# A change to a kernel

A Trainium2 kernel in Tile for eight cores. Each change is traced through the code before it is run; then its result is given, and at the end why.

## The inputs

From the reference program:

~~~python
kernel_name = 'mk_adaln_d1_jaxref_r4_270ce2'
~~~

The reference program's inputs, by name, type and shape, before any split over the cores:

~~~text
L0_attn_x: bfloat16 [16, 512, 256]
L0_attn_Wq: bfloat16 [256, 256]
L0_attn_bq: bfloat16 [256]
L0_attn_Wk: bfloat16 [256, 256]
L0_attn_bk: bfloat16 [256]
L0_attn_Wv: bfloat16 [256, 256]
L0_attn_bv: bfloat16 [256]
L0_attn_Wpos: bfloat16 [256, 256]
L0_attn_bpos: bfloat16 [256]
L0_attn_Wo: bfloat16 [256, 256]
L0_attn_bo: bfloat16 [256]
L0_ffn_router_w: bfloat16 [16, 256]
L0_ffn_router_b: bfloat16 [16]
L0_ffn_w1: bfloat16 [1024, 256]
L0_ffn_b1: bfloat16 [1024]
L0_ffn_w2: bfloat16 [256, 1024]
L0_ffn_b2: bfloat16 [256]
L0_c: bfloat16 [16, 256]
L0_wmod: bfloat16 [256, 1536]
~~~

## The kernel

This version passes the check below. Lines that stand in the diff are not repeated here, as marked.

~~~python
# ... lines 1 to 3 stand in the diff
from concourse import bass, mybir
from concourse.kernels.custom_comms.operand import get_peer_info
from concourse.libnrt import PhysicalAddress, logical_to_physical_core_id
AF = mybir.ActivationFunctionType
ALU = mybir.AluOpType
BF = mybir.dt.bfloat16
F32 = mybir.dt.float32
AXES = ("core_a", "core_b", "hbm")
B, T, D, H, DH = 2, 512, 256, 16, 16
NF = 55
BIG = 1.0e30
def input_shard_spec():
    return {"L0_attn_x": (AXES, None, None), "L0_c": (AXES, None)}
def _tables():
    w = 1 / 10000.0 ** (2 * np.arange(128) / 256)
    nk = 40
    n = NF - nk
    u = (np.arange(n) + 0.5) / (n - 0.5)
    th = np.concatenate([w[:nk], w[nk] * np.sin(u * np.pi * 0.3) / np.sin(np.pi * 0.3)])
    t = np.arange(T)
    def fit(fn):
        basis, target = fn(np.outer(th, t)), fn(np.outer(w, t))
        a = np.vstack([basis.T, np.eye(NF) * 1e-6])
        r = np.vstack([target.T, np.zeros((NF, 128))])
        sol = np.linalg.lstsq(a, r, rcond=None)[0].T
        assert abs(sol @ basis - target).max() < 1e-6
        return sol
    cc, cs = fit(np.cos), fit(np.sin)
    c, s = np.cos(np.outer(th, t)), np.sin(np.outer(th, t))
    TC = np.zeros((128, T))
    TS = np.zeros((128, T))
    BAS = np.zeros((128, T))
    TC[:NF], TC[NF : 2 * NF], TC[112:] = c, c, 1.0
    TS[:NF], TS[NF : 2 * NF] = s, s
    BAS[:NF], BAS[NF : 2 * NF], BAS[2 * NF] = c, s, 1.0
    CM = np.zeros((256, 2, 128))
    CM[1::2, 0, :NF] = cc
    CM[0::2, 0, NF : 2 * NF] = -cs
# ... lines 42 to 55 stand in the diff
    return cast(first), cast(second), cast(EX[:16].reshape(16, 1024))
def kernel(tc, ins, outs):
    nc = tc.nc
    PE, V, S, G = nc.tensor, nc.vector, nc.scalar, nc.gpsimd
    out = outs[0]
    x = ins["L0_attn_x"]
    first, second, ex = _tables()
    first_d = nc.inline_tensor(first, name="tab_first")
    second_d = nc.inline_tensor(second, name="tab_second")
    ex_d = nc.inline_tensor(ex, name="tab_ex")
    with (
        tc.sbuf_pool(name="cst", bufs=1) as cp,
        tc.sbuf_pool(name="wrk", bufs=2) as wp,
# ... lines 69 to 79 stand in the diff
    nc.scalar.dma_start(out=c_sb[:], in_=ins["L0_c"][:, :])
# ... lines 81 to 87 stand in the diff
    IC = cst1[:, 640:896]
    def loadw(key, eng):
        w = ins[key]
        n = w.shape[1]
# ... lines 92 to 145 stand in the diff
        for i in range(2):
            for dc in range(2):
                for k in range(2):
                    col = (idx + i) * 256 + dc * 128
                    PE.matmul(ps[:, i, dc, :], lhsT=wmod[:, k, col : col + 128], rhs=cT[:, k, :], start=k == 0, stop=k == 1)
# ... lines 151 to 157 stand in the diff
        for i in range(n):
            V.bn_stats(out=st[:, i, :], in_=src[:, i, :])
        for i in range(n):
            V.bn_aggr(out=mv[:, i, :], in_=st[:, i, :])
# ... lines 162 to 343 stand in the diff
            V.reciprocal(out=rc[:], in_=av[:, :, :, 16])
            V.tensor_tensor(
                out=Ot[u][:, :, o * 128 : o * 128 + 128].rearrange("p q (h d) -> p q h d", d=16), in0=av[:, :, :, 0:16],
                in1=bc(rc[:].unsqueeze(3), [128, 2, 8, 16]), op=ALU.mult,
# ... lines 348 to 361 stand in the diff
                for qt in range(2):
                    PE.transpose(ps[:, c, qt * 128 : qt * 128 + 128], Ot[u][:, qt, c * 128 : c * 128 + 128], ident)
            V.tensor_copy(out=OT[:], in_=ps[:])
        def s1():
# ... lines 366 to 407 stand in the diff
                m = 2 * mp + i
# ... lines 409 to 415 stand in the diff
        def f2():
# ... lines 417 to 427 stand in the diff
                if rank:
                    peer = get_peer_info(arm.pa, root)
                    cc.remote_dma(
                        recv[:, rank, 2 * u : 2 * u + 2, :], y[:], remote_sem=cc.sems[u], pid=peer.peer_pid,
                        routing_id=peer.peer_routing_id, dma_engine_mask=peer.peer_dma_mask,
                    )
                else:
                    nc.sync.dma_start(out=out[b].rearrange("(t p) d -> p t d", p=128)[:, q0 : q0 + 2, :], in_=y[:])
                    if u == 0:
                        cc.wait_entry_barrier(synchronizes=[recv[:]])
                    n = 0
                    for r in range(1, 8):
                        p = PhysicalAddress.from_phys(logical_to_physical_core_id(arm.logical + r))
                        n += bin(get_peer_info(p, arm.pa).peer_dma_mask).count("1")
                    cc.wait_inc(cc.sems[u], n, acquire=[recv[:, :, 2 * u : 2 * u + 2, :]])
                    for r in range(1, 8):
                        nc.sync.dma_start(
                            out=out[2 * r + b].rearrange("(t p) d -> p t d", p=128)[:, q0 : q0 + 2, :],
# ... lines 446 to 466 stand in the diff
~~~

## The check

Each version is built for the chip and then run in the instruction-level simulator with its race detector on. The run must end, and the outputs must be finite and agree with the reference within bounds. A version can fail by a data race, a semaphore race, a deadlock, NaN or inf, wrong values, a read of memory that it has not written, or a refusal by the build. The simulator fills memory that was never written with NaN and refuses most reads of bytes that still belong to an earlier tile. Tile gives a tile its slot at its first write; tiles of one tag take their slots in the order in which the code first writes them, while other ready work may be reordered; a deadlock over slots is found when the kernel is built.

## Change 1, to the kernel above

~~~diff
--- before.py
+++ after.py
@@ -1,3 +1,4 @@
+from contextlib import ExitStack
 import ml_dtypes
 import numpy as np
 import concourse.tile as tile
@@ -42,14 +43,15 @@
     CM[0::2, 1, :NF] = cs
     CM[1::2, 1, NF : 2 * NF] = cc
     IC = np.zeros((128, 2, 128))
-    for j in range(4):
-        for d in range(16):
-            IC[32 * j + d, 0, 112 + d] = 1.0
+    par = np.zeros((128, 2))
+    for p in range(128):
+        IC[p, 0, 112 + p % 16] = 1.0
+        par[p, (p // 16) % 2] = 1.0
     EX = np.zeros((128, 8, 128))
     for i in range(16):
         EX[i, i // 2, 64 * (i % 2) : 64 * (i % 2) + 64] = 1.0
     first = np.concatenate(
-        [np.eye(128), CM.reshape(2, 128, 256).transpose(1, 0, 2).reshape(128, 512), IC.reshape(128, 256)], axis=1
+        [np.eye(128), CM.reshape(2, 128, 256).transpose(1, 0, 2).reshape(128, 512), IC.reshape(128, 256), par], axis=1
     )
     second = np.concatenate([TC, TS, BAS], axis=1)
     cast = lambda a: np.ascontiguousarray(a.astype(ml_dtypes.bfloat16))
@@ -69,11 +71,13 @@
         tc.psum_pool(name="ps", bufs=1) as pp,
     ):
         recv = cp.tile([128, 8, 8, 256], BF, name="recv")
-        with tc.collective(replica_groups=[list(range(8))], shared_outs=[recv[:]], sems=4) as cc:
-            _body(tc, nc, ins, out, x, first_d, second_d, ex_d, cp, wp, pp, recv, cc)
-def _body(tc, nc, ins, out, x, first_d, second_d, ex_d, cp, wp, pp, recv, cc):
+        with ExitStack() as stack, tc.collective(replica_groups=[list(range(8))], shared_outs=[recv[:]], sems=4) as cc:
+            _body(tc, nc, ins, out, x, first_d, second_d, ex_d, cp, wp, pp, recv, cc, stack)
+def _body(tc, nc, ins, out, x, first_d, second_d, ex_d, cp, wp, pp, recv, cc, stack):
     PE, V, S, G = nc.tensor, nc.vector, nc.scalar, nc.gpsimd
     bc = lambda ap, shape: ap.broadcast_to(shape)
+    dp = tc.tile_pool(name="dram", bufs=1, space=bass.MemoryType.DRAM)
+    dp = stack.enter_context(dp)
     def work(shape, dt=F32, name="work"):
         return pp.tile(shape, dt, name=name, tag="work", bufs=3)
     c_sb = cp.tile([2, 256], BF, name="c_sb")
@@ -81,7 +85,7 @@
     xt = [cp.tile([128, 4, 256], BF, name=f"x{b}") for b in range(B)]
     xv = [x[b].rearrange("(t p) d -> p t d", p=128) for b in range(B)]
     nc.sync.dma_start(out=xt[0][:], in_=xv[0])
-    cst1 = cp.tile([128, 128 + 512 + 256], BF, name="cst1")
+    cst1 = cp.tile([128, 898], BF, name="cst1")
     nc.scalar.dma_start(out=cst1[:], in_=first_d[:, :])
     ident = cst1[:, 0:128]
     CM = cst1[:, 128:640].rearrange("p (c n) -> p c n", c=2)
@@ -92,54 +96,59 @@
         t = cp.tile([128, w.shape[0] // 128, n], BF, name=key)
         eng.dma_start(out=t[:], in_=w[:, :].rearrange("(c p) n -> p c n", p=128))
         return t
+    def loadb(key, n, eng):
+        t = cp.tile([128, n], BF, name=key)
+        eng.dma_start(out=t[:], in_=ins[key][:].partition_broadcast(128))
+        return t
     wmod_d = ins["L0_wmod"][:, :].rearrange("(c p) n -> p c n", p=128)
     wmod = cp.tile([128, 2, 1536], BF, name="wmod")
     nc.sync.dma_start(out=wmod[:, :, 0:512], in_=wmod_d[:, :, 0:512])
     wpos = loadw("L0_attn_Wpos", nc.scalar)
-    wq = loadw("L0_attn_Wq", nc.sync)
-    wk = loadw("L0_attn_Wk", nc.scalar)
+    wk = loadw("L0_attn_Wk", nc.sync)
+    wq = loadw("L0_attn_Wq", nc.scalar)
     cst2 = cp.tile([128, 1536], BF, name="cst2")
-    nc.sync.dma_start(out=cst2[:], in_=second_d[:, :])
-    TC, TS, BAS = cst2[:, 0:512], cst2[:, 512:1024], cst2[:, 1024:1536]
+    nc.sync.dma_start(out=cst2[:, 0:1024], in_=second_d[:, 0:1024])
+    TC, TS = cst2[:, 0:512], cst2[:, 512:1024]
+    bqP = cp.tile([128, 2], BF, name="bqP")
+    with nc.allow_non_contiguous_dma("256 bias elements"):
+        nc.scalar.dma_start(out=bqP[:], in_=ins["L0_attn_bq"][:].rearrange("(c p) -> p c", p=128))
     wv = loadw("L0_attn_Wv", nc.scalar)
-    bqP = cp.tile([128, 4], BF, name="bqP")
-    V.memset(bqP[:], 0.0)
-    bq_v = ins["L0_attn_bq"][:].rearrange("(g j d) -> j d g", g=4, j=4)
-    with nc.allow_non_contiguous_dma("64 bias elements"):
-        for j in range(4):
-            nc.sync.dma_start(out=bqP[32 * j : 32 * j + 16, :], in_=bq_v[j])
-    bvB = cp.tile([128, 256], BF, name="bvB")
-    nc.scalar.dma_start(out=bvB[:], in_=ins["L0_attn_bv"][:].partition_broadcast(128))
-    nc.sync.dma_start(out=xt[1][:], in_=xv[1])
+    bvB = loadb("L0_attn_bv", 256, nc.scalar)
+    R = cp.tile([128, 16, 512], BF, name="R")
+    for q in range(4):
+        nc.sync.dma_start(
+            out=R[0:112, 4 * q : 4 * q + 4, :],
+            in_=second_d[0:112, 1024:1536].unsqueeze(1).broadcast_to([112, 4, 512]),
+        )
+        if q == 0:
+            nc.sync.dma_start(out=xt[1][:], in_=xv[1])
     wo = loadw("L0_attn_Wo", nc.sync)
     nc.sync.dma_start(out=wmod[:, :, 512:1536], in_=wmod_d[:, :, 512:1536])
     w1 = loadw("L0_ffn_w1", nc.sync)
     w2 = loadw("L0_ffn_w2", nc.sync)
     rw = cp.tile([16, 256], BF, name="rw")
     nc.sync.dma_start(out=rw[:], in_=ins["L0_ffn_router_w"][:, :])
-    EX = cp.tile([17, 1024], BF, name="EX")
+    EX = cp.tile([128, 1024], BF, name="EX")
+    G.memset(EX[:], 0.0)
     nc.sync.dma_start(out=EX[0:16, :], in_=ex_d[:, :])
     nc.sync.dma_start(out=EX[16:17, :], in_=ins["L0_ffn_b1"][:].unsqueeze(0))
-    rows = cp.tile([1, 3, 256], BF, name="rows")
-    nc.sync.dma_start(out=rows[:, 0, :], in_=ins["L0_attn_bo"][:].unsqueeze(0))
-    nc.sync.dma_start(out=rows[:, 1, :], in_=ins["L0_ffn_b2"][:].unsqueeze(0))
-    nc.sync.dma_start(out=rows[:, 2, 0:16], in_=ins["L0_ffn_router_b"][:].unsqueeze(0))
-    ones = cp.tile([1, 128], BF, name="ones")
-    V.memset(ones[:], 1.0)
+    boB = loadb("L0_attn_bo", 256, nc.sync)
+    b2B = loadb("L0_ffn_b2", 256, nc.sync)
+    rbB = loadb("L0_ffn_router_b", 16, nc.sync)
     eps = cp.tile([128, 1], F32, name="eps")
     V.memset(eps[:], 1e-5)
     S.preload_act_table_set("natural_log_exp_and_others")
-    th = cp.tile([2, 256], F32, name="th")
-    S.activation(th[:], c_sb[:], AF.Exp, scale=-1.0)
+    psc = work([128, 2, 2])
+    for k in range(2):
+        PE.matmul(psc[:, k, :], lhsT=c_sb[:, k * 128 : k * 128 + 128], rhs=ident[0:2, 0:2], start=True, stop=True)
+    cF = cp.tile([128, 2, 2], F32, name="cF")
+    th = cp.tile([128, 2, 2], F32, name="th")
+    cT = cp.tile([128, 2, 2], BF, name="cT")
+    V.tensor_copy(out=cF[:], in_=psc[:])
+    S.activation(th[:], cF[:], AF.Exp, scale=-1.0)
     V.tensor_scalar(out=th[:], in0=th[:], scalar1=1.0, scalar2=None, op0=ALU.add)
     V.reciprocal(out=th[:], in_=th[:])
-    sc = cp.tile([2, 256], BF, name="sc")
-    V.tensor_tensor(out=sc[:], in0=th[:], in1=c_sb[:], op=ALU.mult)
-    psc = work([128, 2, 2])
-    for k in range(2):
-        PE.matmul(psc[:, k, :], lhsT=sc[:, k * 128 : k * 128 + 128], rhs=ident[0:2, 0:2], start=True, stop=True)
-    cT = cp.tile([128, 2, 2], BF, name="cT")
-    V.tensor_copy(out=cT[:], in_=psc[:])
+    V.tensor_tensor(out=cT[:], in0=th[:], in1=cF[:], op=ALU.mult)
     modT = cp.tile([128, 4, 2, 2], F32, name="modT")
     def mod_cols(slot, idx):
         ps = work([128, 2, 2, 2])
@@ -151,7 +160,7 @@
         V.tensor_copy(out=modT[:, slot, :, :], in_=ps[:, 0, :, :])
         V.tensor_scalar(out=modT[:, slot + 1, :, :], in0=ps[:, 1, :, :], scalar1=1.0, scalar2=None, op0=ALU.add)
     mod_cols(0, 0)
-    def layernorm(src, n, dst, eng):
+    def layernorm(src, n, dst, engs):
         st = wp.tile([128, n, 6], F32, name="st", tag=f"st{n}")
         mv = wp.tile([128, n, 2], F32, name="mv", tag=f"mv{n}")
         rs = wp.tile([128, n], F32, name="rs", tag=f"rs{n}")
@@ -162,182 +171,178 @@
         S.activation(rs[:], mv[:, :, 1], AF.Ln, bias=eps[:])
         S.activation(rs[:], rs[:], AF.Exp, scale=-0.5)
         for i in range(n):
-            eng.tensor_scalar(
+            engs[i % len(engs)].tensor_scalar(
                 out=dst[:, i, :], in0=src[:, i, :], scalar1=mv[:, i, 0:1], scalar2=rs[:, i : i + 1],
                 op0=ALU.subtract, op1=ALU.mult,
             )
-    wqP = cp.tile([128, 2, 16, 32], BF, name="wqP")
-    wposP = cp.tile([128, 2, 16, 32], BF, name="wposP")
-    G.memset(wqP[:], 0.0)
-    G.memset(wposP[:], 0.0)
-    G.tensor_copy(out=wposP[:, :, :, 0:16], in_=wpos[:].rearrange("p c (h d) -> p c h d", d=16))
-    G.tensor_copy(out=wqP[:, :, :, 0:16], in_=wq[:].rearrange("p c (h d) -> p c h d", d=16))
-    WL = cp.tile([128, 4, 2, 128], BF, name="WL")
-    for g in range(4):
-        ps = work([128, 256])
-        for k in range(2):
-            PE.matmul(
-                ps[:], lhsT=wposP[:, k, 4 * g : 4 * g + 4, :].rearrange("p h d -> p (h d)"), rhs=CM[:, k, :],
-                start=k == 0, stop=k == 1,
-            )
-        V.tensor_tensor(out=WL[:, g, :, :].rearrange("p s n -> p (s n)"), in0=ps[:], in1=IC, op=ALU.add)
-    R = [cp.tile([128, 16, 512], BF, name=f"R{b}") for b in range(B)]
-    QT = [cp.tile([128, 4, 512], BF, name=f"QT{b}") for b in range(B)]
+    WL = cp.tile([128, 2, 2, 256], BF, name="WL")
+    WB = cp.tile([128, 2, 256], BF, name="WB")
+    parF = cp.tile([128, 2], F32, name="parF")
+    def wl():
+        V.tensor_copy(out=parF[:], in_=cst1[:, 896:898])
+        for c in range(2):
+            ps = work([128, 256])
+            for k in range(2):
+                PE.matmul(ps[:], lhsT=wpos[:, k, c * 128 : c * 128 + 128], rhs=CM[:, k, :], start=k == 0, stop=k == 1)
+            V.tensor_tensor(out=WB[:, c, :], in0=ps[:], in1=IC, op=ALU.add)
+        for c in range(2):
+            for par in range(2):
+                G.tensor_scalar(out=WL[:, par, c, :], in0=WB[:, c, :], scalar1=parF[:, par : par + 1], scalar2=None, op0=ALU.mult)
+    QT = [cp.tile([128, 2, 512], BF, name=f"QT{b}") for b in range(B)]
     KT = [cp.tile([128, 2, 512], BF, name=f"KT{b}") for b in range(B)]
     VT = [cp.tile([128, 4, 16, 17], BF, name=f"VT{b}") for b in range(B)]
     def prep(b):
         steps = []
         xn = wp.tile([128, 4, 256], BF, name="xn", tag="xn")
         hT = wp.tile([128, 2, 512], BF, name="hT", tag="hT")
-        steps.append(lambda: layernorm(xt[b], 4, xn, V))
+        steps.append(lambda: layernorm(xt[b], 4, xn, [V, G]))
         def tr(c):
             ps = work([128, 512], BF)
             for i in range(4):
                 PE.transpose(ps[:, i * 128 : i * 128 + 128], xn[:, i, c * 128 : c * 128 + 128], ident)
-            V.tensor_scalar(
-                out=hT[:, c, :], in0=ps[:], scalar1=modT[:, 1, c, b : b + 1], scalar2=modT[:, 0, c, b : b + 1],
-                op0=ALU.mult, op1=ALU.add,
-            )
-        steps += [lambda: tr(0), lambda: tr(1)]
+            sc1, sc2 = modT[:, 1, c, b : b + 1], modT[:, 0, c, b : b + 1]
+            if c == 0:
+                V.tensor_scalar(out=hT[:, c, :], in0=ps[:], scalar1=sc1, scalar2=sc2, op0=ALU.mult, op1=ALU.add)
+            else:
+                S.activation(hT[:, c, :], ps[:], AF.Identity, scale=sc1, bias=sc2)
         def kproj(c):
             ps = work([128, 512])
             for k in range(2):
                 PE.matmul(ps[:], lhsT=wk[:, k, c * 128 : c * 128 + 128], rhs=hT[:, k, :], start=k == 0, stop=k == 1)
             S.activation(KT[b][:, c, :], ps[:], AF.Copy)
-            for h in range(8):
-                eng = nc.sync
-                eng.dma_start(out=R[b][112:128, c * 8 + h, :], in_=KT[b][16 * h : 16 * h + 16, c, :])
-        def qproj(g):
+            if b == 1:
+                nc.sync.dma_start(out=kds[c][:], in_=KT[b][:, c, :])
+                return
+            h0 = 8 * c
+            if c == 0:
+                for h in range(4):
+                    (nc.sync, nc.scalar)[h % 2].dma_start(out=R[112:128, h, :], in_=KT[b][16 * h : 16 * h + 16, c, :])
+                h0 = 4
+            n = 8 * c + 8 - h0
+            kd = dp.tile([n * 16, 512], BF, name="kd", tag=f"kd{c}{b}")
+            nc.sync.dma_start(out=kd[:], in_=KT[b][128 - 16 * n : 128, c, :])
+            nc.sync.dma_start(out=R[112:128, h0 : h0 + n, :], in_=kd[:].rearrange("(h d) k -> d h k", d=16))
+        def qproj(c):
             ps = work([128, 512])
             for k in range(2):
-                PE.matmul(
-                    ps[:], lhsT=wqP[:, k, 4 * g : 4 * g + 4, :].rearrange("p h d -> p (h d)"), rhs=hT[:, k, :],
-                    start=k == 0, stop=k == 1,
-                )
-            V.tensor_scalar(out=QT[b][:, g, :], in0=ps[:], scalar1=bqF[:, g : g + 1], scalar2=None, op0=ALU.add)
+                PE.matmul(ps[:], lhsT=wq[:, k, c * 128 : c * 128 + 128], rhs=hT[:, k, :], start=k == 0, stop=k == 1)
+            if c == 0:
+                V.tensor_scalar(out=QT[b][:, c, :], in0=ps[:], scalar1=bqF[:, c : c + 1], scalar2=None, op0=ALU.add)
+            else:
+                S.activation(QT[b][:, c, :], ps[:], AF.Identity, bias=bqF[:, c : c + 1])
         def vproj(i):
-            ps = work([128, 256])
-            for k in range(2):
-                PE.matmul(ps[:], lhsT=hT[:, k, i * 128 : i * 128 + 128], rhs=wv[:, k, :], start=k == 0, stop=k == 1)
+            ps = work([128, 2, 256])
+            for ii in range(2):
+                for k in range(2):
+                    PE.matmul(ps[:, ii, :], lhsT=hT[:, k, (i + ii) * 128 : (i + ii) * 128 + 128], rhs=wv[:, k, :], start=k == 0, stop=k == 1)
             V.tensor_tensor(
-                out=VT[b][:, i, :, 0:16], in0=ps[:].rearrange("p (h d) -> p h d", d=16),
-                in1=bvB[:].rearrange("p (h d) -> p h d", d=16), op=ALU.add,
+                out=VT[b][:, i : i + 2, :, 0:16], in0=ps[:].rearrange("p t (h d) -> p t h d", d=16),
+                in1=bc(bvB[:].rearrange("p (h d) -> p h d", d=16).unsqueeze(1), [128, 2, 16, 16]), op=ALU.add,
             )
-        steps.append(lambda: kproj(0))
-        steps += [lambda g=g: qproj(g) for g in range(2)]
-        steps += [lambda i=i: vproj(i) for i in range(4)]
-        steps.append(lambda: kproj(1))
-        steps += [lambda g=g: qproj(g) for g in range(2, 4)]
-        return steps
-    bqF = cp.tile([128, 4], F32, name="bqF")
+        steps += [lambda: tr(0), lambda: tr(1), lambda: kproj(0), lambda: qproj(0)]
+        return steps, [lambda: vproj(0), lambda: vproj(2), lambda: kproj(1), lambda: qproj(1)]
+    kds = [dp.tile([128, 512], BF, name=f"kds{c}") for c in range(2)]
+    def kload(c):
+        nc.sync.dma_start(out=R[112:128, 8 * c : 8 * c + 8, :], in_=kds[c][:].rearrange("(h d) k -> d h k", d=16))
+    bqF = cp.tile([128, 2], F32, name="bqF")
     V.tensor_copy(out=bqF[:], in_=bqP[:])
     for b in range(B):
         G.memset(VT[b][:, :, :, 16:17], 1.0)
-    order = [0, 4, 1, 5, 2, 6, 3, 7, 8, 12, 9, 13, 10, 14, 11, 15]
-    for b in range(B):
-        for h in order:
-            G.tensor_copy(out=R[b][0:112, h, :], in_=BAS[0:112, :])
-        if b == 0:
-            for step in prep(0):
-                step()
+    mbs = [cp.tile([128, 2, 128], BF, name=f"mb{i}") for i in range(2)]
+    mbTs = [cp.tile([128, 256], BF, name=f"mbT{i}") for i in range(2)]
+    for i in range(2):
+        G.memset(mbs[i][:], 0.0)
+        G.memset(mbs[i][:, :, 16:17], 1.0)
+        G.memset(mbTs[i][:], 0.0)
     woG = [cp.tile([128, 2, 256], BF, name=f"woG{b}") for b in range(B)]
     w2G = [cp.tile([128, 8, 256], BF, name=f"w2G{b}") for b in range(B)]
-    boG = [cp.tile([1, 2, 256], BF, name=f"boG{b}") for b in range(B)]
+    xg = [cp.tile([128, 4, 256], F32, name=f"xg{b}") for b in range(B)]
+    b2G = [cp.tile([128, 256], F32, name=f"b2G{b}") for b in range(B)]
     w1T = cp.tile([128, 2, 1024], BF, name="w1T")
     w2T = cp.tile([128, 8, 256], BF, name="w2T")
     rwT = cp.tile([128, 2, 16], BF, name="rwT")
     cB = cp.tile([128, 2, 2, 128], BF, name="cB")
-    def gates():
-        steps = []
-        def gate(b, k, idx):
-            if idx == 2:
-                V.tensor_copy(out=cB[:, :, b, :], in_=bc(cT[:, :, b : b + 1], [128, 2, 128]))
-            ps = work([128, 256])
-            for kk in range(2):
-                PE.matmul(ps[:], lhsT=cB[:, kk, b, :], rhs=wmod[:, kk, idx * 256 : idx * 256 + 256], start=kk == 0, stop=kk == 1)
-            g0 = wp.tile([128, 256], F32, name="g0", tag="g0")
-            sg = wp.tile([128, 256], F32, name="sg", tag="sg")
-            gg = wp.tile([128, 256], BF, name="gg", tag="gg")
-            V.tensor_copy(out=g0[:], in_=ps[:])
-            G.tensor_scalar(out=sg[:], in0=g0[:], scalar1=0.0, scalar2=2.0, op0=ALU.is_ge, op1=ALU.mult)
-            G.tensor_scalar(out=sg[:], in0=sg[:], scalar1=1.0, scalar2=None, op0=ALU.subtract)
-            G.tensor_tensor(out=g0[:], in0=g0[:], in1=sg[:], op=ALU.mult)
-            G.tensor_scalar(out=g0[:], in0=g0[:], scalar1=0.25, scalar2=None, op0=ALU.max)
-            G.tensor_tensor(out=gg[:], in0=g0[:], in1=sg[:], op=ALU.mult)
-            if k == 0:
-                G.tensor_tensor(out=woG[b][:], in0=wo[:], in1=bc(gg[:].unsqueeze(1), [128, 2, 256]), op=ALU.mult)
-                G.tensor_tensor(out=boG[b][:, 0, :], in0=rows[:, 0, :], in1=gg[0:1, :], op=ALU.mult)
-            else:
-                G.tensor_tensor(out=w2G[b][:], in0=w2T[:], in1=bc(gg[:].unsqueeze(1), [128, 8, 256]), op=ALU.mult)
-                G.tensor_tensor(out=boG[b][:, 1, :], in0=rows[:, 1, :], in1=gg[0:1, :], op=ALU.mult)
-        def t1(c, half):
-            ps = work([128, 512], BF)
-            for i in range(4):
-                PE.transpose(ps[:, i * 128 : i * 128 + 128], w1[:, 4 * half + i, c * 128 : c * 128 + 128], ident)
-            V.tensor_copy(out=w1T[:, c, half * 512 : half * 512 + 512], in_=ps[:])
-        def t2(q):
-            ps = work([128, 2, 256], BF)
+    def gate(b, k, idx):
+        if idx == 2:
+            V.tensor_copy(out=cB[:, :, b, :], in_=bc(cT[:, :, b : b + 1], [128, 2, 128]))
+        ps = work([128, 256])
+        for kk in range(2):
+            PE.matmul(ps[:], lhsT=cB[:, kk, b, :], rhs=wmod[:, kk, idx * 256 : idx * 256 + 256], start=kk == 0, stop=kk == 1)
+        g0 = wp.tile([128, 256], F32, name="g0", tag="g0")
+        sg = wp.tile([128, 256], F32, name="sg", tag="sg")
+        gg = wp.tile([128, 256], BF, name="gg", tag="gg")
+        V.tensor_copy(out=g0[:], in_=ps[:])
+        V.tensor_scalar(out=sg[:], in0=g0[:], scalar1=0.0, scalar2=2.0, op0=ALU.is_ge, op1=ALU.mult)
+        V.tensor_scalar(out=sg[:], in0=sg[:], scalar1=1.0, scalar2=None, op0=ALU.subtract)
+        V.tensor_tensor(out=g0[:], in0=g0[:], in1=sg[:], op=ALU.mult)
+        V.scalar_tensor_tensor(out=gg[:], in0=g0[:], scalar=0.25, in1=sg[:], op0=ALU.max, op1=ALU.mult)
+        if k == 0:
+            G.tensor_tensor(out=woG[b][:], in0=wo[:], in1=bc(gg[:].unsqueeze(1), [128, 2, 256]), op=ALU.mult)
+            G.tensor_tensor(out=g0[:], in0=gg[:], in1=boB[:], op=ALU.mult)
+            G.tensor_tensor(out=xg[b][:], in0=xt[b][:], in1=bc(g0[:].unsqueeze(1), [128, 4, 256]), op=ALU.add)
+        else:
+            G.tensor_tensor(out=w2G[b][:], in0=w2T[:], in1=bc(gg[:].unsqueeze(1), [128, 8, 256]), op=ALU.mult)
+            G.tensor_tensor(out=b2G[b][:], in0=gg[:], in1=b2B[:], op=ALU.mult)
+    def t1(c, half):
+        ps = work([128, 512], BF)
+        for i in range(4):
+            PE.transpose(ps[:, i * 128 : i * 128 + 128], w1[:, 4 * half + i, c * 128 : c * 128 + 128], ident)
+        S.activation(w1T[:, c, half * 512 : half * 512 + 512], ps[:], AF.Copy)
+    def t2(q):
+        ps = work([128, 2, 256], BF)
+        for i in range(2):
+            for c in range(2):
+                m = 2 * q + i
+                PE.transpose(ps[:, i, c * 128 : c * 128 + 128], w2[:, c, m * 128 : m * 128 + 128], ident)
+        S.activation(w2T[:, 2 * q : 2 * q + 2, :], ps[:], AF.Copy)
+    def trw():
+        ps = work([128, 2, 16], BF)
+        for c in range(2):
+            PE.transpose(ps[:, c, :], rw[:, c * 128 : c * 128 + 128], ident[0:16, 0:16])
+        V.tensor_copy(out=rwT[:], in_=ps[:])
+    Lt = {}
+    def lbuild(u, q):
+        b, q0 = u // 2, 256 * (u % 2)
+        c = q // 2
+        L = wp.tile([128, 4, 256], BF, name="L", tag="L", bufs=2)
+        prod = []
+        for s, tab in ((0, TC), (1, TS)):
+            pst = [work([128, 2, 256]) for _ in range(2)]
+            for par in range(2):
+                for i in range(2):
+                    r = 32 * (2 * (q % 2) + i)
+                    PE.matmul(
+                        pst[i][:, par, :], lhsT=WL[r : r + 32, par, c, 128 * s : 128 * s + 128],
+                        rhs=QT[b][r : r + 32, c, q0 : q0 + 256], start=True, stop=True,
+                    )
             for i in range(2):
-                for c in range(2):
-                    m = 2 * q + i
-                    PE.transpose(ps[:, i, c * 128 : c * 128 + 128], w2[:, c, m * 128 : m * 128 + 128], ident)
-            V.tensor_copy(out=w2T[:, 2 * q : 2 * q + 2, :], in_=ps[:])
-        def tr():
-            ps = work([128, 2, 16], BF)
-            for c in range(2):
-                PE.transpose(ps[:, c, :], rw[:, c * 128 : c * 128 + 128], ident[0:16, 0:16])
-            V.tensor_copy(out=rwT[:], in_=ps[:])
-        steps.append(lambda: gate(0, 0, 2))
-        steps.append(lambda: mod_cols(2, 3))
-        steps += [lambda c=c, q=q: t1(c, q) for c in range(2) for q in range(2)]
-        steps += [lambda q=q: t2(q) for q in range(4)]
-        steps.append(tr)
-        steps.append(lambda: gate(0, 1, 5))
-        steps.append(lambda: gate(1, 0, 2))
-        steps.append(lambda: gate(1, 1, 5))
-        return steps
-    Lt = {}
-    def lbuild(u, pair):
-        b, q0 = u // 2, 256 * (u % 2)
-        h0 = order[2 * pair]
-        j, g = h0 % 4, h0 // 4
-        L = wp.tile([128, 2, 256], BF, name="L", tag="L", bufs=3)
-        ts = []
-        for s, tab in ((0, TC), (1, TS)):
-            ps = work([128, 2, 256])
-            for i in range(2):
-                PE.matmul(
-                    ps[:, i, :], lhsT=WL[32 * j : 32 * j + 16, g + i, s, :],
-                    rhs=QT[b][32 * j : 32 * j + 16, g + i, q0 : q0 + 256], start=True, stop=True,
-                )
-            t = wp.tile([128, 2, 256], BF, name=f"t{s}", tag=f"t{s}", bufs=3)
-            V.tensor_tensor(out=t[:], in0=ps[:], in1=bc(tab[:, q0 : q0 + 256].unsqueeze(1), [128, 2, 256]), op=ALU.mult)
-            ts.append(t)
-        eng = G if pair % 2 == 0 else V
-        eng.tensor_tensor(out=L[:], in0=ts[0][:], in1=ts[1][:], op=ALU.add)
-        Lt[u, pair] = L
+                t = wp.tile([128, 2, 256], BF, name=f"t{s}", tag=f"t{s}", bufs=3)
+                V.tensor_tensor(out=t[:], in0=pst[i][:], in1=bc(tab[:, q0 : q0 + 256].unsqueeze(1), [128, 2, 256]), op=ALU.mult)
+                prod.append(t)
+        for i in range(2):
+            eng = V if (u == 0 and q == 0) else G
+            eng.tensor_tensor(out=L[:, 2 * i : 2 * i + 2, :], in0=prod[i][:], in1=prod[2 + i][:], op=ALU.add)
+        Lt[u, q] = L
     avt, Ot = {}, {}
-    def heads(u, pair):
+    def head(u, h):
         b = u // 2
-        L = Lt.pop((u, pair))
-        o = pair // 4
-        if pair % 4 == 0:
+        L = Lt[u, h // 4]
+        o = h // 8
+        if h % 8 == 0:
             avt[u, o] = pp.tile([128, 2, 8, 17], F32, name="av", tag="av", bufs=1)
         av = avt[u, o]
-        for i in range(2):
-            h = order[2 * pair + i]
-            ps = pp.tile([128, 4, 256], F32, name="S", tag="S", bufs=2)
+        ps = pp.tile([128, 4, 256], F32, name="S", tag="S", bufs=2)
+        for kt in range(4):
+            PE.matmul(ps[:, kt, :], lhsT=R[:, h, kt * 128 : kt * 128 + 128], rhs=L[:, h % 4, :], start=True, stop=True)
+        P = wp.tile([128, 4, 256], BF, name="P", tag="P", bufs=4)
+        S.activation(P[:], ps[:], AF.Exp, scale=0.25)
+        for qt in range(2):
             for kt in range(4):
-                PE.matmul(ps[:, kt, :], lhsT=R[b][:, h, kt * 128 : kt * 128 + 128], rhs=L[:, i, :], start=True, stop=True)
-            P = wp.tile([128, 4, 256], BF, name="P", tag="P", bufs=4)
-            S.activation(P[:], ps[:], AF.Exp, scale=0.25)
-            for qt in range(2):
-                for kt in range(4):
-                    PE.matmul(
-                        av[:, qt, h % 8, :], lhsT=P[:, kt, qt * 128 : qt * 128 + 128], rhs=VT[b][:, kt, h, :],
-                        start=kt == 0, stop=kt == 3,
-                    )
-        if pair % 4 == 3:
+                PE.matmul(
+                    av[:, qt, h % 8, :], lhsT=P[:, kt, qt * 128 : qt * 128 + 128], rhs=VT[b][:, kt, h, :],
+                    start=kt == 0, stop=kt == 3,
+                )
+        if h % 8 == 7:
             if o == 0:
                 Ot[u] = wp.tile([128, 2, 256], BF, name="O", tag="O")
             rc = wp.tile([128, 2, 8], F32, name="rc", tag="rc")
@@ -348,14 +353,14 @@
             )
     def post(u):
         b, q0 = u // 2, 2 * (u % 2)
-        steps = []
         OT = wp.tile([128, 2, 256], BF, name="OT", tag="OT")
         x1 = wp.tile([128, 2, 256], F32, name="x1", tag="x1")
+        x1b = wp.tile([128, 2, 256], F32, name="x1b", tag="x1b")
         xn2 = wp.tile([128, 2, 256], BF, name="xn2", tag="xn2")
         h2T = wp.tile([128, 2, 256], BF, name="h2T", tag="h2T")
-        mbT = wp.tile([17, 256], BF, name="mbT", tag="mbT")
         hid = wp.tile([128, 8, 256], BF, name="hid", tag="hid")
         y = wp.tile([128, 2, 256], BF, name="y", tag="y")
+        mb, mbT = mbs[u % 2], mbTs[u % 2]
         def s0():
             ps = work([128, 2, 256], BF)
             for c in range(2):
@@ -366,42 +371,37 @@
             ps = work([128, 2, 256])
             for qt in range(2):
                 for c in range(2):
-                    PE.matmul(ps[:, qt, :], lhsT=OT[:, c, qt * 128 : qt * 128 + 128], rhs=woG[b][:, c, :], start=c == 0, stop=False)
-                PE.matmul(ps[:, qt, :], lhsT=ones[:], rhs=boG[b][:, 0, :], start=False, stop=True)
-            V.tensor_tensor(out=x1[:], in0=ps[:], in1=xt[b][:, q0 : q0 + 2, :], op=ALU.add)
-            layernorm(x1, 2, xn2, G)
+                    PE.matmul(ps[:, qt, :], lhsT=OT[:, c, qt * 128 : qt * 128 + 128], rhs=woG[b][:, c, :], start=c == 0, stop=c == 1)
+            V.tensor_tensor(out=x1[:], in0=ps[:], in1=xg[b][:, q0 : q0 + 2, :], op=ALU.add)
+            layernorm(x1, 2, xn2, [V, G])
+            G.tensor_tensor(out=x1b[:], in0=x1[:], in1=bc(b2G[b][:].unsqueeze(1), [128, 2, 256]), op=ALU.add)
         def s2():
             ps = work([128, 2, 256], BF)
             for c in range(2):
                 for qt in range(2):
                     PE.transpose(ps[:, c, qt * 128 : qt * 128 + 128], xn2[:, qt, c * 128 : c * 128 + 128], ident)
-            for c in range(2):
-                V.tensor_scalar(
-                    out=h2T[:, c, :], in0=ps[:, c, :], scalar1=modT[:, 3, c, b : b + 1], scalar2=modT[:, 2, c, b : b + 1],
-                    op0=ALU.mult, op1=ALU.add,
-                )
+            sc1, sc2 = [modT[:, 3, c, b : b + 1] for c in range(2)], [modT[:, 2, c, b : b + 1] for c in range(2)]
+            V.tensor_scalar(out=h2T[:, 0, :], in0=ps[:, 0, :], scalar1=sc1[0], scalar2=sc2[0], op0=ALU.mult, op1=ALU.add)
+            S.activation(h2T[:, 1, :], ps[:, 1, :], AF.Identity, scale=sc1[1], bias=sc2[1])
         def s3():
             ps = work([128, 2, 16])
             for qt in range(2):
                 for c in range(2):
-                    PE.matmul(ps[:, qt, :], lhsT=h2T[:, c, qt * 128 : qt * 128 + 128], rhs=rwT[:, c, :], start=c == 0, stop=False)
-                PE.matmul(ps[:, qt, :], lhsT=ones[:], rhs=rows[:, 2, 0:16], start=False, stop=True)
+                    PE.matmul(ps[:, qt, :], lhsT=h2T[:, c, qt * 128 : qt * 128 + 128], rhs=rwT[:, c, :], start=c == 0, stop=c == 1)
             lg = wp.tile([128, 2, 16], F32, name="lg", tag="lg")
             mx = wp.tile([128, 2, 8], F32, name="mx", tag="mx")
             mr = wp.tile([128, 2, 16], F32, name="mr", tag="mr")
-            mb = wp.tile([128, 2, 17], BF, name="mb", tag="mb")
-            V.tensor_copy(out=lg[:], in_=ps[:])
+            V.tensor_tensor(out=lg[:], in0=ps[:], in1=bc(rbB[:].unsqueeze(1), [128, 2, 16]), op=ALU.add)
             for qt in range(2):
                 V.max(out=mx[:, qt, :], in_=lg[:, qt, :])
             V.memset(mx[:, :, 4:8], -3.0e38)
             for qt in range(2):
                 V.match_replace(out=mr[:, qt, :], in_to_replace=mx[:, qt, :], in_values=lg[:, qt, :], imm_value=3.0e38)
-            G.memset(mb[:, :, 16:17], 1.0)
             V.tensor_scalar(out=mb[:, :, 0:16], in0=mr[:], scalar1=2.9e38, scalar2=-BIG, op0=ALU.is_lt, op1=ALU.mult)
-            pm = work([17, 256], BF)
+            pm = work([128, 256], BF)
             for qt in range(2):
                 PE.transpose(pm[:, qt * 128 : qt * 128 + 128], mb[:, qt, :], ident)
-            V.tensor_copy(out=mbT[:], in_=pm[:])
+            V.tensor_copy(out=mbT[0:17, :], in_=pm[0:17, :])
         def f1(mp):
             ps = work([128, 2, 256])
             for i in range(2):
@@ -409,7 +409,7 @@
                 for c in range(2):
                     PE.matmul(ps[:, i, :], lhsT=w1T[:, c, m * 128 : m * 128 + 128], rhs=h2T[:, c, :], start=c == 0, stop=False)
                 PE.matmul(ps[:, i, :], lhsT=EX[:, m * 128 : m * 128 + 128], rhs=mbT[:], start=False, stop=True)
-            if u == 3 and mp % 2 == 1:
+            if mp % 2 == 1:
                 S.activation(hid[:, 2 * mp : 2 * mp + 2, :], ps[:], AF.Relu)
             else:
                 V.tensor_scalar(out=hid[:, 2 * mp : 2 * mp + 2, :], in0=ps[:], scalar1=0.0, scalar2=None, op0=ALU.max)
@@ -417,11 +417,9 @@
             ps = work([128, 2, 256])
             for qt in range(2):
                 for m in range(8):
-                    PE.matmul(ps[:, qt, :], lhsT=hid[:, m, qt * 128 : qt * 128 + 128], rhs=w2G[b][:, m, :], start=m == 0, stop=False)
-                PE.matmul(ps[:, qt, :], lhsT=ones[:], rhs=boG[b][:, 1, :], start=False, stop=True)
-            V.tensor_tensor(out=y[:], in0=ps[:], in1=x1[:], op=ALU.add)
+                    PE.matmul(ps[:, qt, :], lhsT=hid[:, m, qt * 128 : qt * 128 + 128], rhs=w2G[b][:, m, :], start=m == 0, stop=m == 7)
+            V.tensor_tensor(out=y[:], in0=ps[:], in1=x1b[:], op=ALU.add)
         def send():
-            inc = None
             for arm in tc.SwitchCoreId([mybir.EngineType.Pool, mybir.EngineType.SP], n=128):
                 rank = arm.logical % 8
                 root = PhysicalAddress.from_phys(logical_to_physical_core_id(arm.logical - rank))
@@ -446,21 +444,38 @@
                             in_=recv[:, r, 2 * u : 2 * u + 2, :],
                         )
         return [s0, s1, s2, s3] + [lambda mp=mp: f1(mp) for mp in range(4)] + [f2, send]
-    side = gates() + prep(1)
+    early, later = prep(0)
+    early[0]()
+    wl()
+    for step in early[1:]:
+        step()
     lbuild(0, 0)
+    for step in later[:2]:
+        step()
+    side = later[2:] + [lambda: gate(0, 0, 2), lambda: mod_cols(2, 3), trw]
+    side += [lambda c=c, q=q: t1(c, q) for c in range(2) for q in range(2)]
+    side += [lambda q=q: t2(q) for q in range(4)]
+    side += [lambda: gate(0, 1, 5)]
+    p1a, p1b = prep(1)
+    extra = {0: p1a + p1b, 1: [lambda: gate(1, 0, 2), lambda: gate(1, 1, 5)], 2: [], 3: []}
     pending = side
     for u in range(4):
-        n = len(pending)
-        done = 0
-        for pair in range(8):
-            nu, npair = (u, pair + 1) if pair < 7 else (u + 1, 0)
-            if nu < 4:
-                lbuild(nu, npair)
-            heads(u, pair)
-            want = n * (pair + 1) // 8
+        pending = pending + extra[u]
+        n, done = len(pending), 0
+        for h in range(16):
+            if h % 4 == 1 and (u, h // 4) != (3, 3):
+                nq = h // 4 + 1
+                if nq < 4:
+                    lbuild(u, nq)
+                elif u < 3:
+                    lbuild(u + 1, 0)
+            head(u, h)
+            want = n * (h + 1) // 16
             while done < want:
                 pending[done]()
                 done += 1
+            if u == 1 and h % 8 == 7:
+                kload(h // 8)
         pending = post(u)
     for step in pending:
         step()
~~~

### Trace

1. Hunks in order.
 - Import of `ExitStack`. IC is rebuilt per partition; `par` adds two columns to `first`, so 898 columns.
 - DRAM pool `dp` is entered on the stack; `cst1` widens to 898.
 - Loads: `loadb`, wk/wq swap queues, `cst2` is filled only in 0:1024, `bqP` becomes [128,2], one R [128,16,512], EX [128,1024], broadcast biases.
 - cT is computed after the transpose.
 - `layernorm` takes an engine list; `wl()`, QT [128,2,512], kproj through `kd`/`kds`, `kload`, paired vproj, persistent `mbs`/`mbTs`, xg/b2G.
 - `lbuild` makes four heads per call (tag L bufs=2, work bufs=3); `head(u,h)`; post without the bias matmuls; a new driver loop.

2. Table columns. 128+512+256+2 = 898, matching `cst1`; `IC = cst1[:, 640:896]` and `parF` reads 896:898. `cst2` columns 1024:1536 are never written. Is anything reading them? BAS is gone, and TC and TS end at 1024. R takes the basis from `second_d[0:112, 1024:1536]` in DRAM: rows 0:112, heads 4q..4q+3 for q=0..3, so all 16 heads. Rows 112:128 come from K.

3. Head arithmetic. Head h=4q+2i+par sits in chunk c=q//2, partitions from 16*(h%8) = 32*(2*(q%2)+i)+16*par. The matmul contracts r=32*(2*(q%2)+i) through r+32, and WL[par] zeroes the other half by `par[p, (p // 16) % 2]`. Head 0: r=0, par=0. Head 7 (q=1,i=1,par=1): r=96, rows 112–127. Head 15 (q=3): c=1, r=96. The result lands in `L[:, 2i+par]`, read as `L[:, h % 4, :]`. `prod` is [s0i0, s0i1, s1i0, s1i1], and the add pairs i with 2+i. Row 112+d is q_d times TC=1; rows 110 and 111 have zero TC and TS, so they add nothing. Values agree.

4. PSUM. S takes 2×2 banks, av 1088 B in one bank, work 3: eight. Do different row tiles write one bank? The Trainium skill's PSUM page makes that a collision. `pst[i]` is a separate tile per i, hence per r; both par matmuls into it share r and use disjoint columns with no accumulation to lose. The fourth pst waits for the VectorE read of an earlier slot before its bank is reused. No collision. In vproj, the ii=1 start clears bits of a finished group only, which leaves its data.

5. Slots in `lbuild`. The fourth pst needs pst s0 i0 released by its multiply, which needs a t0 slot; with bufs=3 that takes an older t0, freed by the previous call's add. That add writes an L whose slot predecessor is two calls back. At h=1 the call builds L1 while L0 is live; at h=5 it builds L2 into L0's slot, last read by head 3, earlier in code. At h=13 it builds the next u's L0 over L2, last read by head 11. Every wait points backwards, so no cycle.

6. Schedule of producers. u=0: side has 2+3+4+4+1=14 steps, extra has 5+4=9, n=23. Head 0 gives want=1 (kproj(1)), head 1 gives 2 (qproj(1)). `lbuild(0,2)`, first needing QT chunk 1, is at h=5; R heads 8+ are read at h=8. vproj(0) and vproj(2) ran before head 0. prep(1) finishes by h=15 of u=0; `lbuild(2,0)` runs at u=1, h=13. In u=1, post(0) uses woG[0], xg[0], w2G[0], b2G[0] and modT 2/3, all from side. gate(1,...) runs in u=1 and is used in u=3.

7. Single R: can batch 1's K overwrite rows batch 0 still reads? kproj for b=1 writes only `kds[c]` and returns. `kload(0)` follows head(1,7), the last batch-0 read of heads 0–7; `kload(1)` follows head(1,15). R is one Tile tile, so those DMA writes get waits on the matmul reads, and u=2 matmuls wait for the DMAs.

8. DRAM bounce. c=0: heads 0–3 go directly; n=4, source partitions 64:128, kd [64,512], destination heads 4..7. c=1: h0=8, n=8, source 0:128. `"(h d) k -> d h k"` gives [16,n,512], equal to R[112:128,...]. The DMA page says DMAs on one queue are not ordered; here kd and kds are pool tiles, so the write-then-read gets a completion wait. Tags kd00, kd10 and names kds0, kds1 are distinct.

9. The stack: the collective exits first, then `dp`, then the PSUM and SBUF pools. `dp` was entered after the outer pools and closes before them. Nothing printed ties the collective to this pool's lifetime.

10. cT. `c_sb` is [2,256], ident[0:2,0:2] is two rows, output [128,2] per k. cF, exp(-c), plus 1, reciprocal, times cF: silu, with cT[p,k,b] in the old layout. The Identity, Relu and Copy activations: the ScalarE skill page says cheap functions are in every set, and scale and bias may be per-partition operands. Reads of PSUM by ScalarE are allowed; GpSimd gets only SBUF operands (parF, WB, xt, gg, x1, b2G).

11. Padded mask. EX is zeroed on 128 rows before rows 0:16 and 16 are loaded. mb is zero with column 16 at 1; mbT is zero below row 17 and rows 0:17 are rewritten each u. So K=128 adds 0×0 only, no NaN. The mb writes of u and u+2 share a tile and are ordered by tracking.

12. Biases. x1 = attention + (xt + gate·bo); x1b = x1 + gate·b2; y = ps + x1b. The gate is max(|g|,0.25) times sign, as before. Router bias is added in VectorE over [128,2,16]. Start and stop flags now close at c==1 or m==7, so every group opens and closes. vproj's four-dim operands have the same rank as the av normalisation's.

13. Space: R drops 16 KiB, wqP and wposP 4 KiB and QT 4 KiB per partition; xg adds 8, x1b 4, b2G 2, smaller biases about 1. Growth is not an issue.

14. No fault is found. The riskiest access is `kload` over R rows 112:128, closed by its place after head(1,7) and head(1,15) and by Tile's tracking of R. Residual risk is the DRAM pool entered within the collective. Forecast: a pass.

Verdict before the run: it passes the check (chance of passing: 84 in 100).

### Result

The version passed the check.

## Why change 1 passed

A near version read memory that it had not written, or went out of bounds:

~~~text
concourse.bass_interp.WorkerFailure: Worker process crashed during simulation: 1 (exit code 1), 2 (exit code 1), 3 (exit code 1), 4 (exit code 1), 5 (exit code 1), 6 (exit code 1), 7 (exit code 1), 8 (exit code 1)
Worker 1 raised RuntimeError: Attempt to read data for sbuf tensor hT_313 (id: 70) accessed memory that's uninitialized
(The other workers' errors are in this exception's `raised`, and on stderr.)
~~~

From that version to this one:

~~~diff
--- before.py
+++ after.py
@@ -211,6 +211,9 @@
                 PE.matmul(ps[:], lhsT=wk[:, k, c * 128 : c * 128 + 128], rhs=hT[:, k, :], start=k == 0, stop=k == 1)
             S.activation(KT[b][:, c, :], ps[:], AF.Copy)
+            if b == 1:
+                nc.sync.dma_start(out=kds[c][:], in_=KT[b][:, c, :])
+                return
             h0 = 8 * c
-            if b == 0 and c == 0:
+            if c == 0:
                 for h in range(4):
                     (nc.sync, nc.scalar)[h % 2].dma_start(out=R[112:128, h, :], in_=KT[b][16 * h : 16 * h + 16, c, :])
@@ -239,4 +242,7 @@
         steps += [lambda: tr(0), lambda: tr(1), lambda: kproj(0), lambda: qproj(0)]
         return steps, [lambda: vproj(0), lambda: vproj(2), lambda: kproj(1), lambda: qproj(1)]
+    kds = [dp.tile([128, 512], BF, name=f"kds{c}") for c in range(2)]
+    def kload(c):
+        nc.sync.dma_start(out=R[112:128, 8 * c : 8 * c + 8, :], in_=kds[c][:].rearrange("(h d) k -> d h k", d=16))
     bqF = cp.tile([128, 2], F32, name="bqF")
     V.tensor_copy(out=bqF[:], in_=bqP[:])
@@ -452,6 +458,5 @@
     side += [lambda: gate(0, 1, 5)]
     p1a, p1b = prep(1)
-    extra = {0: [], 1: p1a[:3] + p1a[4:] + p1b[:2] + p1b[3:] + [lambda: gate(1, 0, 2), lambda: gate(1, 1, 5)], 2: [], 3: []}
-    kdma1 = [p1a[3], p1b[2]]
+    extra = {0: p1a + p1b, 1: [lambda: gate(1, 0, 2), lambda: gate(1, 1, 5)], 2: [], 3: []}
     pending = side
     for u in range(4):
@@ -465,6 +470,4 @@
                 elif u < 3:
                     lbuild(u + 1, 0)
-            if u == 1 and h == 15:
-                pass
             head(u, h)
             want = n * (h + 1) // 16
@@ -472,6 +475,6 @@
                 pending[done]()
                 done += 1
-            if u == 1 and h in (7, 15):
-                kdma1[h // 8]()
+            if u == 1 and h % 8 == 7:
+                kload(h // 8)
         pending = post(u)
     for step in pending:
~~~

The weakest place is batch 1's K. R is now shared, so batch 1's keys may enter rows 112:128 only after batch 0's heads have read them.

The near version did this by postponing the whole projection: `kdma1 = [p1a[3], p1b[2]]` holds the two `kproj` steps, called in u=1 at h=7 and h=15. Its pending list in u=1 had 10 `post(0)` steps plus 9 extras, 19 in all. At h=7, `want` is 19*8//16 = 9, so not even `post(0)` was finished; `tr(0)` and `tr(1)`, the 12th and 13th steps, come at h=10. `kproj(0)` therefore issued its matmul with `rhs=hT[:, k, :]` before any write of batch 1's `hT`. The message names `hT_313` as uninitialized; that matmul is the only reader of `hT` that this order puts before its writers.

Here `extra = {0: p1a + p1b, ...}` keeps `tr(0), tr(1), kproj(0)` in order, and all 23 steps of u=0 end by h=15. `kproj` for b=1 stores into `kds[c]`, and only `kload(h // 8)` waits until after heads 7 and 15 of u=1. The deciding rule, a first write in code order before the read, comes from the message and the code.

On a chip. No chip run of this version is shown, and a pass in the simulator leaves that open.

The trace in hindsight. Step 6 decided it, with n=23 and "prep(1) finishes by h=15 of u=0"; step 7 adds where `kload` stands. Step 6 closes the real risk by order alone: no step names `hT` or checks its writers before `kproj`.

Step 7 is false in "kproj for b=1 writes only `kds[c]`": `S.activation(KT[b][:, c, :], ps[:], AF.Copy)` runs before the return, so KT[1] is written too, besides the work PSUM tile. The conclusion about R stands, since neither is R. Step 5 is also false in "freed by the previous call's add": with two t0 tiles per call and three slots, the t0 of i=0 takes the slot of i=1 from two calls back, and only that of i=1 waits on the previous call. Both waits still point backwards.

The simulator pass settles the doubt in step 14 over the DRAM pool inside the collective, for the build and the checker only.

To carry over. When a step is pulled out of an ordered list and run at a fixed trip of a paced loop, count how many pending steps have run by that trip and check that the writers of everything it reads are among them.
